# A change to a kernel

A Trainium2 kernel in raw Bass. Each change is traced through the code before it is run; then its result is given, and at the end why.

## The inputs

The reference program's inputs, by name, type and shape:

~~~text
x: float32 [8, 128, 128]
ctx_768: float32 [8, 128, 96]
L0_xattn_Wv: float32 [64, 128]
L0_xattn_bv: float32 [64]
L0_xattn_Wt: float32 [64, 96]
L0_xattn_bt: float32 [64]
L0_ffn_w_gate: float32 [384, 128]
L0_ffn_w_up: float32 [384, 128]
L0_ffn_w_down: float32 [128, 384]
L1_xattn_Wq: float32 [128, 1024]
L1_xattn_Wk: float32 [96, 1024]
L1_xattn_Wv: float32 [96, 1024]
L1_xattn_Wout: float32 [1024, 128]
L1_xattn_bout: float32 [128]
L1_ffn_gate_w: float32 [128, 8]
L1_ffn_gate_b: float32 [8]
L1_ffn_w1: float32 [8, 128, 512]
L1_ffn_b1: float32 [8, 512]
L1_ffn_w2: float32 [8, 512, 128]
L1_ffn_b2: float32 [8, 128]
~~~

## The kernel

This version passes the check below. Parts that the changes do not touch are left out, as marked.

~~~python
import concourse.bass as bass
from concourse import mybir
from contextlib import ExitStack
def xattn_ffn_two_layers(nc, x, ctx_768, L0_xattn_Wv, L0_xattn_bv, L0_xattn_Wt, L0_xattn_bt, L0_ffn_w_gate,
                         L0_ffn_w_up, L0_ffn_w_down, L1_xattn_Wq, L1_xattn_Wk, L1_xattn_Wv, L1_xattn_Wout,
                         L1_xattn_bout, L1_ffn_gate_w, L1_ffn_gate_b, L1_ffn_w1, L1_ffn_b1, L1_ffn_w2,
                         L1_ffn_b2, out):
    fp32, fp32r, u32 = mybir.dt.float32, mybir.dt.float32r, mybir.dt.uint32
    ALU, ACT, AX = mybir.AluOpType, mybir.ActivationFunctionType, mybir.AxisListType
    P = 128
    NB, S, D = x.shape
    C = ctx_768.shape[2]
    T = NB * S
    HALF = T // 2
    CH = NB // 2
# ... lines 16 to 19 left out
    NH = L1_xattn_Wq.shape[1] // P
    DH = P
    NE, _, F1 = L1_ffn_w1.shape
    FC1 = F1 // P
# ... lines 24 to 36 left out
    with es:
        def sb(name, shape, dt=fp32):
            return es.enter_context(nc.sbuf_tensor(name, shape, dt))
        def sem(name):
            return es.enter_context(nc.semaphore(name))
        ident = sb("ident", [P, P])
# ... lines 43 to 47 left out
        xs = sb("xs", [P, NB, D])
        xn = sb("xn", [P, NB, D])
        xnT = sb("xnT", [P, T])
        xnT_hi = sb("xnT_hi", [P, T], fp32r)
        xnT_lo = sb("xnT_lo", [P, T], fp32r)
# ... lines 53 to 60 left out
        ctxT = sb("ctxT", [C, T])
        ctxT_hi = sb("ctxT_hi", [C + 1, T], fp32r)
        ctxT_lo = sb("ctxT_lo", [C, T], fp32r)
        wv0 = sb("wv0", [HD, D])
        wt0 = sb("wt0", [HD, C])
        bv0 = sb("bv0", [HD, 1])
        bt0 = sb("bt0", [HD, 1])
        wT0 = sb("wT0", [P, 2, HD])
        nsq = sb("nsq", [P, 2, NB])
        rn = sb("rn", [P, 2, NB])
        NWB = 3 * FC0 * NBLK
        wf = sb("wf", [P, 3, FC0 * NBLK, BLK])
        wf_s = sb("wf_s", [P, NWB])
        wf_rs = sb("wf_rs", [P, NWB])
# ... lines 75 to 82 stand in the diff
        BW = D + 1
        Bh = sb("Bh", [C + 1, NH, BW])
        Acur_hi = sb("Acur_hi", [D, 2, C], fp32r)
        Acur_lo = sb("Acur_lo", [D, 2, C], fp32r)
        qT_hi = sb("qT_hi", [C + 1, 2, T], fp32r)
        qT_lo = sb("qT_lo", [C, 2, T], fp32r)
        tmax = sb("tmax", [P, NB])
        Z = sb("Z", [P, C + CH], fp32r)
        rsum = sb("rsum", [P, 2, CH])
        O = sb("O", [C + 1, 2, HALF])
        P_hi = sb("P_hi", [P, NB, HALF], fp32r)
        P_lo = sb("P_lo", [P, NB, HALF], fp32r)
        R = sb("R", [P, 9 * T])
        gw = sb("gw", [D, NE])
        gb = sb("gb", [1, NE])
        b1n = sb("b1n", [NE * FC1, P])
        b1T = sb("b1T", [P, NE * FC1])
        b1cur = sb("b1cur", [P, 2, FC1])
        w1 = sb("w1", [D, NE, F1])
# ... lines 102 to 107 stand in the diff
        topi = sb("topi", [P, NB, 8], u32)
        topf = sb("topf", [P, NB, 8])
        iota_i = sb("iota_i", [P, NE], mybir.dt.int32)
        iota_f = sb("iota_f", [P, NE])
        dtop = sb("dtop", [P, NB])
        etop = sb("etop", [P, NB])
        g01 = sb("g01", [P, 2, NB])
        gate_a = sb("gate_a", [P, NB, NE])
# ... lines 116 to 122 stand in the diff
        A32 = R[:, 7 * T:7 * T + NH * C].rearrange("p (h c) -> p h c", h=NH)
        hT = R[:, 8 * T:8 * T + 2 * (D + 2 * C)].rearrange("p (a c) -> p a c", a=2)
# ... lines 125 to 130 stand in the diff
        ld = {n: sem("ld_" + n) for n in ("x0", "x1", "ctx", "w0", "wf", "watt", "wout", "small", "w1", "w2")}
        const_step, const_ready = sem("const_step"), sem("const_ready")
        dve_done, act_done, pool_done = sem("dve_done"), sem("act_done"), sem("pool_done")
        var_ready, rstd_ready, xn_ready = sem("var_ready"), sem("rstd_ready"), sem("xn_ready")
        xT_ps, xT_ready, xT_hi_ready, xT_lo_ready = sem("xT_ps"), sem("xT_ready"), sem("xT_hi_ready"), sem("xT_lo_ready")
        ctxT_ps, ctxT_ready, ctxT_lo_ready = sem("ctxT_ps"), sem("ctxT_ready"), sem("ctxT_lo_ready")
        wT0_ps, wT0_ready = sem("wT0_ps"), sem("wT0_ready")
        t_ps, t_ready, v_ps, v_ready = sem("t_ps"), sem("t_ready"), sem("v_ps"), sem("v_ready")
        nsq_ps, nsq_ready, rn_pow, rn_ready = sem("nsq_ps"), sem("nsq_ready"), sem("rn_pow"), sem("rn_ready")
        rt_ps, dots_ps, cos_used = sem("rt_ps"), sem("dots_ps"), sem("cos_used")
        hT_ps, hT_ready, AB_ps, AB_ready, A_lo_ready = (sem("hT_ps"), sem("hT_ready"), sem("AB_ps"), sem("AB_ready"),
                                                        sem("A_lo_ready"))
        wq_ready, wfT_ps, wfT_ready = sem("wq_ready"), sem("wfT_ps"), sem("wfT_ready")
        am_ready, amT_ps, gmax_read = sem("am_ready"), sem("amT_ps"), sem("gmax_read")
        raw_ps, raw_ready, xq_ready = sem("raw_ps"), sem("raw_ready"), sem("xq_ready")
        ng_ready, sig_ready, no_ready, down_ps, x_added = (sem("ng_ready"), sem("sig_ready"), sem("no_ready"),
                                                           sem("down_ps"), sem("x_added"))
        Acur_ready, q_ps, q_hi_ready, q_lo_ready = sem("Acur_ready"), sem("q_ps"), sem("q_hi_ready"), sem("q_lo_ready")
        max_ps, max_read, z_ready, z_ps, mrow_ready = (sem("max_ps"), sem("max_read"), sem("z_ready"), sem("z_ps"),
                                                       sem("mrow_ready"))
        st_ps, exp_ready, pv_ps, o_ready = sem("st_ps"), sem("exp_ready"), sem("pv_ps"), sem("o_ready")
        y_ps, rs_ready, y_added = sem("y_ps"), sem("rs_ready"), sem("y_added")
        bout_ps, bout_added = sem("bout_ps"), sem("bout_added")
        b1T_ps, b1T_ready, logit_ps, logit_read = sem("b1T_ps"), sem("b1T_ready"), sem("logit_ps"), sem("logit_read")
        dtop_ready, etop_ready, gates_ready, gT_ps, gT_ready, b2_ps = (
            sem("dtop_ready"), sem("etop_ready"), sem("gates_ready"), sem("gT_ps"), sem("gT_ready"), sem("b2_ps"))
# ... lines 157 to 165 stand in the diff
        FIRST_MAX_BANKS = (2, 3, 5, 7)
        Z_AT = 6
        O_AT = 3
        Y_AT = 5
        assert sum(MAX_AT) == 2 * CH and len(MAX_AT) == NB and LAG <= O_AT < Y_AT
        HI_DVE = (0, 2, 4, 6)
# ... lines 172 to 177 stand in the diff
                sp.dma_start(dst, src).then_inc(s, 16)
            for h in range(2):
                load(xs[:, h * CH:(h + 1) * CH, :], x[h * CH:(h + 1) * CH].rearrange("b s d -> s b d"), ld[f"x{h}"])
            load(wt0[:, :], L0_xattn_Wt, ld["w0"])
            load(wv0[:, :], L0_xattn_Wv, ld["w0"])
            load(bt0[:, :], L0_xattn_bt.rearrange("(h o) -> h o", o=1), ld["w0"])
            load(bv0[:, :], L0_xattn_bv.rearrange("(h o) -> h o", o=1), ld["w0"])
            for i, w in enumerate((L0_ffn_w_gate, L0_ffn_w_up)):
                load(wf[:, i, :, :].rearrange("p (c n) k -> p c (n k)", c=FC0),
                     w.rearrange("(c p) d -> p c d", p=P), ld["wf"])
            load(wf[:, 2, :, :].rearrange("p n k -> p (n k)"), L0_ffn_w_down, ld["wf"])
            load(wout[:, :, :], L1_xattn_Wout.rearrange("(h j) d -> j h d", j=DH), ld["wout"])
            load(bout[:, :], L1_xattn_bout.rearrange("(o d) -> o d", o=1), ld["small"])
            load(gw[:, :], L1_ffn_gate_w, ld["small"])
# ... lines 192 to 202 stand in the diff
        @block.gpsimd
        def _(pool):
            nc.gpsimd.memset(ident[:, :], 0.0)
            nc.gpsimd.memset(ones[:, :], 1.0)
            nc.gpsimd.memset(magic[:, :], MAGIC)
            nc.gpsimd.memset(minus_half[:, :], -0.5)
            nc.gpsimd.memset(base_e[:, :], E1)
            nc.gpsimd.memset(ctx_hi[:, :, C:C + 1].bitcast(fp32), 1.0)
            nc.gpsimd.memset(ctx_lo[:, :, C:CW].bitcast(fp32), 0.0)
            nc.gpsimd.memset(Z[:, :].bitcast(fp32), 0.0)
            nc.gpsimd.memset(A_hi[:, NH, :].bitcast(fp32), 0.0)
            nc.gpsimd.memset(A_lo[:, NH, :].bitcast(fp32), 0.0)
            nc.gpsimd.iota(iota_i[:, :], [[1, NE]], base=0, channel_multiplier=0).then_inc(const_step, 1)
            pool.wait_ge(const_step, 1)
            nc.gpsimd.affine_select(out=ident[:, :], in_=ident[:, :], compare_op=ALU.not_equal, fill=1.0, base=0,
                                    pattern=[[-1, P]], channel_multiplier=1).then_inc(const_ready, 1)
            def rstd_pow(k):
                b = slice(0, NB) if k < 2 else slice((k % 2) * CH, (k % 2 + 1) * CH)
# ... lines 221 to 230 left out
            pool.wait_ge(ld["ctx"], 16)
            nc.gpsimd.tensor_copy(ctx_hi[:, :, 0:C], ctx[:, :, :]).then_inc(ctx_split, 1)
            pool.wait_ge(ctx_split, 1)
            nc.gpsimd.tensor_tensor(out=ctx_lo[:, :, 0:C], in0=ctx[:, :, :], in1=ctx_hi[:, :, 0:C].bitcast(fp32),
                                    op=ALU.subtract).then_inc(ctx_split, 1)
            rstd_pow(1)
            pool.wait_ge(AB_ready, NH)
            nc.gpsimd.tensor_tensor(out=A_lo[:, 0:NH, :], in0=A32, in1=A_hi[:, 0:NH, :].bitcast(fp32),
                                    op=ALU.subtract).then_inc(A_lo_ready, 1)
            def stage_A(h, buf):
                src_hi = A_hi[:, bass.ds(h, 1), :].rearrange("p o c -> p (o c)").bitcast(fp32)
                src_lo = A_lo[:, bass.ds(h, 1), :].rearrange("p o c -> p (o c)").bitcast(fp32)
                nc.gpsimd.tensor_copy(Acur_hi[:, buf, :], src_hi)
                nc.gpsimd.tensor_copy(Acur_lo[:, buf, :], src_lo).then_inc(Acur_ready, 1)
# ... lines 245 to 257 stand in the diff
                n = NB * u + t
                if t in HI_DVE:
                    pool.wait_ge(p_hi_dve, len(HI_DVE) * u + HI_DVE.index(t) + 1)
                else:
                    pool.wait_ge(exp_ready, n + 1)
                nc.gpsimd.tensor_tensor(out=P_lo[:, t, :], in0=E[:, t, :], in1=P_hi[:, t, :].bitcast(fp32),
                                        op=ALU.subtract).then_inc(p_lo_pool, 1)
            def head(h, buf, stage=True):
                for f in range(2):
                    for t in LO_POOL:
                        if f == 0 and t == LO_POOL[2] and stage:
                            pool.wait_ge(q_ps, 2 * h + 2)
                        exp_lo(2 * h + f, t)
                        if f == 0 and t == LO_POOL[2] and stage:
                            stage_A(h + 2, buf)
            head(0, 0)
            with pool.Fori(0, NH // 2 - 1) as i:
                head(2 * i + 1, 1)
                head(2 * i + 2, 0)
# ... lines 277 to 285 stand in the diff
            def transpose_half(k, h, bank):
                for j in range(CH):
                    pe.wait_ge(xn_ready, NB * k + CH * h + j + 1)
                    i = tr(ps[:, bank, j * P:(j + 1) * P], xn[:, CH * h + j, :], ident[:, :])
                i.then_inc(xT_ps, 1)
            pe.wait_ge(const_ready, 1)
            pe.wait_ge(ld["ctx"], 16)
            for b in range(NB):
                i = tr(ps[0:C, b // CH, (b % CH) * P:(b % CH + 1) * P], ctx[:, b, :], ident[:, :])
                if b % CH == CH - 1:
                    i.then_inc(ctxT_ps, 1)
            pe.wait_ge(ld["w0"], 64)
            tr(ps[0:C, 2, 0:HD], wt0[:, :], ident[0:HD, 0:HD])
            tr(ps[0:D, 2, HD:2 * HD], wv0[:, :], ident[0:HD, 0:HD]).then_inc(wT0_ps, 1)
            pe.wait_ge(wT0_ready, 1)
            for h in range(2):
                pe.wait_ge(ctxT_ready, h + 1)
                mm(ps[0:HD, 3 + h, :], wT0[0:C, 0, :], ctxT[:, h * HALF:(h + 1) * HALF], start=True, stop=True
# ... lines 304 to 306 left out
            def squared_norms(i, sq, bank):
                for b in range(NB):
                    j = mm(ps[:, bank, b:b + 1], sq[:, b * P:(b + 1) * P], ones[0:HD, 0:1],
# ... lines 310 to 312 left out
            for h in range(2):
                pe.wait_ge(xT_ready, h + 1)
                mm(ps[0:HD, 3 + h, :], wT0[:, 1, :], xnT[:, h * HALF:(h + 1) * HALF], start=True, stop=True
# ... lines 316 to 319 left out
            for b in range(NB):
                i = mm(ps[:, 5 + b // CH, (b % CH) * P:(b % CH + 1) * P], vT[:, b * P:(b + 1) * P],
# ... lines 322 to 331 left out
            pe.wait_ge(ld["watt"], 48)
            pe.wait_ge(ld["wout"], 16)
            def head_transposes(h):
# ... lines 335 to 337 left out
                cols = slice(h * DH, (h + 1) * DH)
                tr(ps[:, bank, 0:D], wq[:, cols], ident[:, :])
                tr(ps[:, bank, D:D + C], wk[:, cols], ident[0:C, 0:C])
                tr(ps[:, bank, D + C:D + 2 * C], wv[:, cols], ident[0:C, 0:C]).then_inc(hT_ps, 1)
            def head_products(h):
# ... lines 343 to 345 left out
                else:
                    pe.wait_ge(AB_ready, h - 1)
# ... lines 348 to 357 left out
            pe.wait_ge(AB_ready, NH)
# ... lines 359 to 364 left out
            pe.wait_ge(ld["small"], 80)
            tr(ps[:, 7, 0:NE * FC1], b1n[:, :], ident[0:NE * FC1, 0:NE * FC1]).then_inc(b1T_ps, 1)
            pe.wait_ge(b1T_ready, 1)
# ... lines 368 to 403 left out
            mm(ps[:, 4, 0:D], ones[0:1, :], bout[:, :], start=True, stop=True).then_inc(bout_ps, 1)
            def project(head, f, hb):
                if f == 0:
                    pe.wait_ge(Acur_ready, head + 1)
                cols = slice(f * HALF, (f + 1) * HALF)
# ... lines 409 to 411 left out
                mm(o, Acur_lo[:, hb, :], xnT_hi[:, cols], start=False, stop=True).then_inc(q_ps, 1)
# ... lines 413 to 429 left out
            def score_tile(u, f, hb, t, first=False):
# ... lines 431 to 438 left out
                mm(o, ctxT_lo[:, k], qT_hi[0:C, hb, q], start=False, stop=True).then_inc(st_ps, 1)
            def output_chunk(u, f, t):
                if t in LO_DVE:
                    pe.wait_ge(p_lo_dve, len(LO_DVE) * u + LO_DVE.index(t) + 1)
                else:
                    pe.wait_ge(p_lo_pool, len(LO_POOL) * u + LO_POOL.index(t) + 1)
# ... lines 445 to 447 left out
                mm(o, ctx_hi[:, t, :], P_lo[:, t, :], start=False, stop=(t == NB - 1)).then_inc(pv_ps, 1)
# ... lines 449 to 489 left out
            for n in range(2 * CH):
                max_tile(0, 0, 0, n, first=True)
# ... lines 492 to 496 left out
            unit(0, 0, 0, 0, first=True)
            unit(1, 0, 1, 0, second=True)
            with pe.Fori(0, NH // 2 - 1) as i:
                for k in range(4):
                    unit(4 * i + 2 + k, 2 * i + 1 + k // 2, k % 2, (k // 2 + 1) % 2)
            unit(2 * NH - 2, NH - 1, 0, 1, n_next=1)
            unit(2 * NH - 1, NH - 1, 1, 1, n_next=0)
            for t in range(NB - LAG, NB):
                output_chunk(2 * NH - 1, 1, t)
            transpose_half(3, 0, 7)
            project_out(2 * NH - 1, NH - 1, 1)
            def router():
                pe.wait_ge(xT_ready, 6)
                pe.wait_ge(xT_lo_ready, 3)
                for b in range(NB):
                    o = ps[:, 7, b * NE:(b + 1) * NE]
                    mm(o, xnT[:, b * P:(b + 1) * P], gw[:, :], start=True, stop=False)
                    i = mm(o, ones[0:1, :], gb[:, :], start=False, stop=True)
                i.then_inc(logit_ps, 1)
            def transpose_gates():
                pe.wait_ge(gates_ready, 1)
                for b in range(NB):
                    i = tr(ps[0:NE, 6 + b // CH, (b % CH) * P:(b % CH + 1) * P], gates[:, b, :], ident[:, :])
# ... lines 520 to 533 stand in the diff
                o = ps[:, s % 4, :]
# ... lines 535 to 580 stand in the diff
            def link(ins):
                count[0] += 1
                ins.then_inc(act_done, 1)
                act.wait_ge(act_done, count[0])
            act.dma_start(ctx[:, :, :], ctx_768.rearrange("b s c -> s b c")).then_inc(ld["ctx"], 16)
            act.dma_start(wq[:, :], L1_xattn_Wq).then_inc(ld["watt"], 16)
            act.dma_start(wk, L1_xattn_Wk).then_inc(ld["watt"], 16)
            act.dma_start(wv, L1_xattn_Wv).then_inc(ld["watt"], 16)
            def cols(h):
                return slice(h * HALF, (h + 1) * HALF)
            act.wait_ge(const_ready, 1)
            af(ident_r[:, :], ident[:, :], ACT.Copy).then_inc(ident_r_ready, 1)
            for h in range(2):
                act.wait_ge(ctxT_ps, h + 1)
                af(ctxT[:, cols(h)], ps[0:C, h, :], ACT.Copy)
                af(ctxT_hi[0:C, cols(h)], ps[0:C, h, :], ACT.Copy).then_inc(ctxT_ready, 1)
            act.wait_ge(wT0_ps, 1)
            af(wT0[0:C, 0, :], ps[0:C, 2, 0:HD], ACT.Copy)
            af(wT0[:, 1, :], ps[:, 2, HD:2 * HD], ACT.Copy).then_inc(wT0_ready, 1)
            def with_bias(src_ps, bias, dst, dst_sq, ready):
                for h in range(2):
                    act.wait_ge(src_ps, h + 1)
                    af(dst[:, cols(h)], ps[0:HD, 3 + h, :], ACT.Identity, bias=bias[:, 0:1])
                    af(dst_sq[:, cols(h)], ps[0:HD, 3 + h, :], ACT.Square, bias=bias[:, 0:1]).then_inc(ready, 1)
            def evacuate_xT(k, bank, plain=True):
                for h in range(2):
                    act.wait_ge(xT_ps, 2 * k + h + 1)
                    af(xnT[:, cols(h)], ps[:, bank + h, :], ACT.Copy).then_inc(xT_ready, 1)
# ... lines 609 to 611 left out
            def keep_products(h):
                act.wait_ge(AB_ps, h + 1)
                bank = (2, 7)[h % 2]
                af(A32[:, h, :], ps[:, bank, 0:C], ACT.Copy)
                af(A_hi[:, h, :], ps[:, bank, 0:C], ACT.Copy)
                af(Bh[0:C, h, 0:D], ps[0:C, bank, P:P + D], ACT.Copy).then_inc(AB_ready, 1)
            for h in range(NH):
# ... lines 619 to 621 left out
                af(hT[:, h % 2, :], ps[:, 3 + h % 2, 0:D + 2 * C], ACT.Copy).then_inc(hT_ready, 1)
# ... lines 623 to 625 left out
            for w in range(3):
                act.wait_ge(wfT_ps, w + 1)
                af(wfT[:, w * FC0:(w + 1) * FC0, :], chunks((3, 4, 2)[w], FC0), ACT.Copy).then_inc(wfT_ready, 1)
            act.wait_ge(b1T_ps, 1)
            af(b1T[:, :], ps[:, 7, 0:NE * FC1], ACT.Copy).then_inc(b1T_ready, 1)
            evacuate_xT(1, 5)
            for j in range(4 * FC0):
                act.wait_ge(raw_ps, j + 1)
                dst = (g_raw, u_raw)[j // (2 * FC0)]
                af(dst[:, j // 2 % FC0, cols(j % 2)], ps[:, j % 5, :], ACT.Copy).then_inc(raw_ready, 1)
            def first_quant_step(k, t):
                af(t, t, ACT.Identity, bias=magic[:, 0:1], scale=qs[:, k, 1:2]).then_inc(vq_ready, 1)
            act.wait_ge(A_lo_ready, 1)
            for c in range(FC0):
                act.wait_ge(ng_ready, c + 1)
                af(sig[:, c, :], g_raw[:, c, :], ACT.Sigmoid, scale=qs[:, 1, 0:1]).then_inc(sig_ready, 1)
# ... lines 642 to 649 left out
            def split_xT(k, h, bank):
                act.wait_ge(xT_ps, 2 * k + h + 1)
                af(xnT_hi[:, cols(h)], ps[:, bank, :], ACT.Copy).then_inc(xT_hi_ready, 1)
                if k == 3:
                    af(xnT[:, cols(h)], ps[:, bank, :], ACT.Copy).then_inc(xT_ready, 1)
            nc.scalar.preload_act_table(ACT.Exp)
            split_xT(2, 0, 0)
            def queries_hi(u, f, hb):
                act.wait_ge(q_ps, u + 1)
                af(qT_hi[0:C, hb, cols(f)], ps[0:C, 6, :], ACT.Copy).then_inc(q_hi_ready, 1)
            def max_row(u, f, hb):
                act.wait_ge(z_ps, u + 1)
                af(qT_hi[C:C + 1, hb, cols(f)], ps[C:C + 1, 7, :], ACT.Copy).then_inc(mrow_ready, 1)
            def take_output(u, f):
                act.wait_ge(pv_ps, NB * (u + 1))
                af(O[:, f, :], ps[0:CW, 4 + f, :], ACT.Copy).then_inc(o_ready, 1)
            def unit(u, f, hb, first=False, n_next=2):
                for t in range(NB):
                    act.wait_ge(st_ps, NB * u + t + 1)
                    if not first:
                        act.wait_ge(pv_ps, NB * (u - 1) + t + 1)
                    i = af(E[:, t, :], ps[:, t % 2, :], ACT.Exp, scale=SM_SCALE)
                    if t in HI_ACT:
                        i = af(P_hi[:, t, :], ps[:, t % 2, :], ACT.Exp, scale=SM_SCALE)
# ... lines 674 to 676 left out
                    if t == O_AT and not first:
# ... lines 678 to 684 left out
            unit(0, 0, 0, first=True)
            unit(1, 1, 0)
            with act.Fori(0, NH // 2 - 1) as i:
                for k in range(4):
                    unit(4 * i + 2 + k, k % 2, (k // 2 + 1) % 2)
            unit(2 * NH - 2, 0, 1, n_next=1)
            unit(2 * NH - 1, 1, 1, n_next=0)
            nc.scalar.preload_act_table(ACT.Gelu)
# ... lines 693 to 708 stand in the diff
            act.wait_ge(gT_ps, 1)
# ... lines 710 to 720 stand in the diff
            v, count = nc.vector, [0]
            def link(ins):
                count[0] += 1
                ins.then_inc(dve_done, 1)
                dve.wait_ge(dve_done, count[0])
            def cols(h):
                return slice(h * HALF, (h + 1) * HALF)
            def chunk_stats(h):
                for b in range(h * CH, (h + 1) * CH):
                    i = v.bn_stats(bstat[:, b, :], xs[:, b, :])
                return i
            def layer_norm_stats(h=None):
                b0, b1 = (0, NB) if h is None else (h * CH, (h + 1) * CH)
# ... lines 734 to 736 left out
                v.tensor_scalar(var_eps[:, b0:b1], mv[:, b0:b1, 1], LN_EPS, None, ALU.add).then_inc(var_ready, 1)
            def half(t, h):
                return t[:, h * CH:(h + 1) * CH, :]
            def layer_norm(k, h=None):
                dve.wait_ge(rstd_ready, k + 1 if h is None else 2 * k + h - 1)
                for b in range(NB) if h is None else range(h * CH, (h + 1) * CH):
                    i = v.tensor_scalar(xn[:, b, :], xs[:, b, :], mv[:, b, 0:1], rstd[:, b:b + 1], ALU.subtract,
                                        ALU.mult)
                    i.then_inc(xn_ready, 1)
            v.memset(ctxT_hi[C:C + 1, :].bitcast(fp32), 1.0)
            v.memset(Bh[0:C, :, D:BW], 0.0)
            v.memset(Bh[C:C + 1, :, 0:D], 0.0)
            v.memset(Bh[C:C + 1, :, D:BW], 1.0)
            for h in range(2):
                dve.wait_ge(ld[f"x{h}"], 16)
# ... lines 752 to 755 left out
            for h in range(2):
                dve.wait_ge(ctxT_ready, h + 1)
                v.tensor_tensor(ctxT_lo[:, cols(h)], ps[0:C, h, :], ctxT_hi[0:C, cols(h)].bitcast(fp32),
                                ALU.subtract).then_inc(ctxT_lo_ready, 1)
            dve.wait_ge(ld["wf"], 48)
# ... lines 761 to 769 left out
            v.tensor_tensor(w3, w3, per_block(wf_s), ALU.mult).then_inc(wq_ready, 1)
# ... lines 771 to 824 left out
            for h in range(2):
                link(first_quant_step(0, half(xn, h)))
                second_quant_step(half(xn, h)).then_inc(xq_ready, 1)
# ... lines 828 to 883 left out
            second_quant_step(sig[:, :, cols(0)]).then_inc(no_ready, 1)
            dve.wait_ge(vq_ready, 2 * FC0)
            second_quant_step(sig[:, :, cols(1)]).then_inc(no_ready, 1)
# ... lines 887 to 890 left out
            def split_xT(k, h, bank):
# ... lines 892 to 894 left out
                v.tensor_tensor(xnT_lo[:, cols(h)], ps[:, bank, :], xnT_hi[:, cols(h)].bitcast(fp32),
                                ALU.subtract).then_inc(xT_lo_ready, 1)
# ... lines 897 to 906 left out
            def queries_lo(u, f, hb):
                dve.wait_ge(q_hi_ready, u + 1)
                v.tensor_tensor(qT_lo[:, hb, cols(f)], ps[0:C, 6, :], qT_hi[0:C, hb, cols(f)].bitcast(fp32),
                                ALU.subtract).then_inc(q_lo_ready, 1)
            def tile_max(u, n, first=False):
                dve.wait_ge(max_ps, 2 * CH * u + n + 1)
                v.tensor_reduce(tmax[:, n:n + 1], ps[:, FIRST_MAX_BANKS[n % 4] if first else 2 + n % 2, :], AX.X, ALU.max).then_inc(max_read, 1)
# ... lines 914 to 919 left out
            def split_exp(u, t):
# ... lines 921 to 923 left out
                if t in HI_DVE:
                    v.tensor_copy(P_hi[:, t, :], E[:, t, :]).then_inc(p_hi_dve, 1)
                if t in LO_DVE:
                    v.tensor_tensor(P_lo[:, t, :], E[:, t, :], P_hi[:, t, :].bitcast(fp32),
                                    ALU.subtract).then_inc(p_lo_dve, 1)
            def add_head(u, f):
# ... lines 930 to 933 left out
                v.reciprocal(rsum[:, f, CH - 1:CH], y_last[:, D:BW]).then_inc(rs_ready, 1)
# ... lines 935 to 940 left out
            def unit(u, f, hb, first=False, n_next=2):
                n_max = 0
                for t in range(NB):
# ... lines 944 to 953 left out
                    if t == Y_AT + 1 and not first:
# ... lines 955 to 961 left out
            for n in range(2 * CH):
                tile_max(0, n, first=True)
            join_tiles(0, first=True)
            queries_lo(1, 1, 0)
            dve.wait_ge(bout_ps, 1)
            v.tensor_tensor(xs[:, :, :], xs[:, :, :],
                            ps[:, 4, 0:D].rearrange("p (o d) -> p o d", o=1).to_broadcast([P, NB, D]), ALU.add
                            ).then_inc(bout_added, 1)
            unit(0, 0, 0, first=True)
            dve.wait_ge(bout_added, 1)
            unit(1, 1, 0)
            with dve.Fori(0, NH // 2 - 1) as i:
                for k in range(4):
                    unit(4 * i + 2 + k, k % 2, (k // 2 + 1) % 2)
            unit(2 * NH - 2, 0, 1, n_next=1)
            unit(2 * NH - 1, 1, 1, n_next=0)
            layer_norm(3, 0)
            add_head(2 * NH - 1, 1)
            dve.wait_ge(y_added, 2 * NH)
            link(chunk_stats(1))
# ... lines 982 to 988 stand in the diff
                i = v.max(top[:, b, :], logit[:, b, :])
            link(i)
            for b in range(NB):
                i = v.max_index(topi[:, b, :], top[:, b, :], logit[:, b, :])
# ... lines 993 to 998 stand in the diff
            link(v.tensor_tensor(g01[:, 1, :], etop[:, :], g01[:, 0, :], ALU.mult))
            def along_e(a):
                return a.rearrange("p (b o) -> p b o", o=1).to_broadcast([P, NB, NE])
            iota_b = iota_f[:, :].rearrange("p (o e) -> p o e", o=1).to_broadcast([P, NB, NE])
            for j, g in ((0, gate_a), (1, gate_b)):
# ... lines 1004 to 1047 stand in the diff
_OUTS = [((8, 128, 128), 'float32')]
def kernel(**inputs):
    import numpy as _np
    import concourse.bacc as _bacc
    from concourse import mybir as _mybir
    from concourse.bass_utils import run_bass_kernel_spmd as _run
    nc = _bacc.Bacc("TRN2", target_bir_lowering=False, num_devices=1)
    arrays, args = {}, []
    for name in _INS:
        a = _np.ascontiguousarray(inputs[name])
        arrays[f"in_{name}_dram"] = a
        args.append(nc.dram_tensor(f"in_{name}_dram", a.shape, _mybir.dt.from_np(a.dtype), kind="ExternalInput").ap())
    for i, (shape, dtype) in enumerate(_OUTS):
        dt = _mybir.dt.from_np(_np.dtype(dtype))
        args.append(nc.dram_tensor(f"out_{i}_dram", shape, dt, kind="ExternalOutput").ap())
    xattn_ffn_two_layers(nc, *args)
    r = _run(nc, [arrays], core_ids=[0])
    got = tuple(r.results[0][f"out_{i}_dram"] for i in range(len(_OUTS)))
    return got[0]
~~~

## The check

Each version is built for the chip and then run in the instruction-level simulator with its race detector on. The run must end, and the outputs must be finite and agree with the reference within bounds. A version can fail by a data race, a semaphore race, a deadlock, NaN or inf, wrong values, a read of memory that it has not written, or a refusal by the build. The simulator fills memory that was never written with NaN and refuses most reads of bytes that still belong to an earlier tile. The race detector takes semaphore waits and drains, with what follows from them, as order. Queue order serves between TensorE's matmuls and transposes, except in the row-tile case below; on another engine it does not order a compute instruction's write after an earlier compute instruction's read, whatever the distance. It also counts as data races, when nothing orders them, two engines on one PSUM bank and 32-partition quadrant, reads included; two matmuls from different row tiles of one tiling mode into one bank and quadrant; and two Pool instructions in which different Q7 cores both read or both write the same 16 partitions, the cores being counted from each operand's start partition. A wait on an engine's compute instruction covers its earlier compute instructions. Most reads of SBUF or PSUM bytes last written under another tensor's name are refused, padding included.

## Change 1, to the kernel above

~~~diff
--- before.py
+++ after.py
@@ -75,8 +75,6 @@
         wfT = sb("wfT", [P, 3 * FC0, P])
         amax = sb("amax", [P, 8, 4])
         qs = sb("qs", [P, 8, 8])
-        wq = sb("wq", [D, NH * DH])
-        wout = sb("wout", [DH, NH, D])
         bout = sb("bout", [1, D])
         A_hi = sb("A_hi", [D, NH + 1, C], fp32r)
         A_lo = sb("A_lo", [D, NH + 1, C], fp32r)
@@ -102,6 +100,8 @@
         w2 = sb("w2", [P, NE, FC1, D])
         w1_hi = sb("w1_hi", [D, 2, F1], fp32r)
         w1_lo = sb("w1_lo", [D, 2, F1], fp32r)
+        w2_hi = sb("w2_hi", [P, 2, FC1 * D], fp32r)
+        w2_lo = sb("w2_lo", [P, 2, FC1 * D], fp32r)
         b2 = sb("b2", [NE, D])
         logit = sb("logit", [P, NB, NE])
         top = sb("top", [P, NB, 8])
@@ -116,7 +116,11 @@
         gate_b = sb("gate_b", [P, NB, NE])
         gates = sb("gates", [P, NB, NE])
         E = R[:, 0:NB * HALF].rearrange("p (n t) -> p n t", n=NB)
-        hid = E
+        gate_rows = R[:, 4 * T:6 * T].rearrange("p (a t) -> p a t", a=2)
+        moeT = R[:, 6 * T:7 * T]
+        term = R[:, 7 * T:8 * T]
+        wq = w1[:, 0:2, :].rearrange("p a f -> p (a f)")
+        wout = w1[:, 2:4, :].rearrange("p a f -> p (a f)").rearrange("p (h d) -> p h d", h=NH)
         wk, wv = R[0:C, 0:NH * DH], R[0:C, NH * DH:2 * NH * DH]
         vT, vsq, tT, tsq = (R[0:HD, (2 + i) * T:(3 + i) * T] for i in range(4))
         cosr = R[:, 6 * T:7 * T].rearrange("p (b d) -> p b d", b=NB)
@@ -125,6 +129,7 @@
         g_raw, u_raw, sig = (R[:, i * FC0 * T:(i + 1) * FC0 * T].rearrange("p (c t) -> p c t", c=FC0)
                              for i in range(3))
         gatesT = ctxT[0:NE, :]
+        gates_dram = nc.dram_tensor("gates_dram", [NE, T], fp32).ap()
         ps = es.enter_context(nc.psum_tensor("ps", [P, 8, HALF], fp32))
         def chunks(bank, n=CH):
             return ps[:, bank, 0:n * P].rearrange("p (b d) -> p b d", b=n)
@@ -157,9 +162,14 @@
         p_hi_dve, p_lo_dve, p_lo_pool = sem("p_hi_dve"), sem("p_lo_dve"), sem("p_lo_pool")
         ctx_split, ident_r_ready, inv_ready, vq_ready, stats_in = (sem("ctx_split"), sem("ident_r_ready"),
                                                                    sem("inv_ready"), sem("vq_ready"), sem("stats_in"))
-        w_split, hid_ps, hid_ready, ey_ps, ey_added = (sem("w_split"), sem("hid_ps"), sem("hid_ready"), sem("ey_ps"),
-                                                        sem("ey_added"))
-        out_stored = sem("out_stored")
+        w_split, w1_hi_ready, w1_lo_ready, w2_hi_ready, w2_lo_ready = (
+            sem("w_split"), sem("w1_hi_ready"), sem("w1_lo_ready"), sem("w2_hi_ready"), sem("w2_lo_ready"))
+        hid_ps, hid_ready, hid_hi_dve, hid_lo_dve, hid_lo_pool = (
+            sem("hid_ps"), sem("hid_ready"), sem("hid_hi_dve"), sem("hid_lo_dve"), sem("hid_lo_pool"))
+        gates_stored = sem("gates_stored")
+        gate_row = [sem(f"gate_row{i}") for i in range(2)]
+        ey_ps, term_ready, moe_init, moe_added = sem("ey_ps"), sem("term_ready"), sem("moe_init"), sem("moe_added")
+        moe_ps, out_ready, out_stored = sem("moe_ps"), sem("out_ready"), sem("out_stored")
         block = es.enter_context(nc.Block())
         LAG = 3
         MAX_AT = [1, 1, 2, 1, 2, 1, 0, 0]
@@ -172,6 +182,15 @@
         LO_DVE = (3, 7)
         HI_ACT = tuple(t for t in range(NB) if t not in HI_DVE)
         LO_POOL = tuple(t for t in range(NB) if t not in LO_DVE)
+        NT = 2 * FC1
+        HID_HI_DVE = (0, 2, 4, 6)
+        HID_LO_POOL = (1, 5)
+        HID_LO_DVE = tuple(s for s in range(NT) if s not in HID_LO_POOL)
+        assert NT == NB
+        def hid_split(e, s):
+            if s in HID_LO_POOL:
+                return hid_lo_pool, len(HID_LO_POOL) * e + HID_LO_POOL.index(s) + 1
+            return hid_lo_dve, len(HID_LO_DVE) * e + HID_LO_DVE.index(s) + 1
         @block.sync
         def _(sp):
             def load(dst, src, s):
@@ -192,11 +211,20 @@
             load(gb[:, :], L1_ffn_gate_b.rearrange("(o d) -> o d", o=1), ld["small"])
             load(b1n[:, :], L1_ffn_b1.rearrange("e (c p) -> (e c) p", p=P), ld["small"])
             load(b2[:, :], L1_ffn_b2, ld["small"])
-            load(w1[:, :, :], L1_ffn_w1.rearrange("e d f -> d e f"), ld["w1"])
             for e in range(NE):
                 load(w2[:, e, :, :], L1_ffn_w2[e].rearrange("(c p) d -> p c d", p=P), ld["w2"])
-            for h in range(2):
-                sp.wait_ge(ey_added, 2 * (NE - 1) + h + 2)
+            sp.wait_ge(AB_ready, NH)
+            load(w1[:, :, :], L1_ffn_w1.rearrange("e d f -> d e f"), ld["w1"])
+            sp.wait_ge(gT_ready, 1)
+            sp.dma_start(gates_dram[:, :], gatesT).then_inc(gates_stored, 16)
+            sp.wait_ge(gates_stored, 16)
+            for e in range(NE):
+                if e >= 2:
+                    sp.wait_ge(term_ready, 2 * (e - 1))
+                sp.dma_start(gate_rows[:, e % 2, :], gates_dram[e:e + 1, :].to_broadcast([P, T])
+                             ).then_inc(gate_row[e % 2], 16)
+            for h in range(2):
+                sp.wait_ge(out_ready, h + 1)
                 sp.dma_start(out[h * CH:(h + 1) * CH].rearrange("b s d -> s b d"), xs[:, h * CH:(h + 1) * CH, :]
                              ).then_inc(out_stored, 16)
             sp.wait_ge(out_stored, 32)
@@ -245,13 +273,17 @@
             pool.wait_ge(A_lo_ready, 1)
             stage_A(0, 0)
             stage_A(1, 1)
-            pool.wait_ge(b1T_ready, 1)
+            pool.wait_ge(ld["w1"], 16)
+            pool.wait_ge(ld["w2"], 16 * NE)
+            w2_first = w2[:, 0:2, :, :].rearrange("p e c d -> p e (c d)")
             nc.gpsimd.tensor_copy(b1cur[:, :, :].rearrange("p a c -> p (a c)"), b1T[:, 0:2 * FC1])
-            pool.wait_ge(ld["w1"], 16)
-            nc.gpsimd.tensor_copy(w1_hi[:, :, :], w1[:, 0:2, :]).then_inc(w_split, 1)
+            nc.gpsimd.tensor_copy(w1_hi[:, :, :], w1[:, 0:2, :])
+            nc.gpsimd.tensor_copy(w2_hi[:, :, :], w2_first).then_inc(w_split, 1)
             pool.wait_ge(w_split, 1)
             nc.gpsimd.tensor_tensor(out=w1_lo[:, :, :], in0=w1[:, 0:2, :], in1=w1_hi[:, :, :].bitcast(fp32),
-                                    op=ALU.subtract).then_inc(w_split, 1)
+                                    op=ALU.subtract)
+            nc.gpsimd.tensor_tensor(out=w2_lo[:, :, :], in0=w2_first, in1=w2_hi[:, :, :].bitcast(fp32), op=ALU.subtract
+                                    ).then_inc(w_split, 1)
             rstd_pow(2)
             rstd_pow(3)
             def exp_lo(u, t):
@@ -277,9 +309,61 @@
             head(NH - 1, 1, stage=False)
             rstd_pow(4)
             rstd_pow(5)
+            def hidden_lo(e, s):
+                if s in HID_HI_DVE:
+                    pool.wait_ge(hid_hi_dve, len(HID_HI_DVE) * e + HID_HI_DVE.index(s) + 1)
+                else:
+                    pool.wait_ge(hid_ready, NT * e + s + 1)
+                nc.gpsimd.tensor_tensor(out=P_lo[:, s, :], in0=E[:, s, :], in1=P_hi[:, s, :].bitcast(fp32),
+                                        op=ALU.subtract).then_inc(hid_lo_pool, 1)
+            def w1_low(e, buf):
+                pool.wait_ge(w1_hi_ready, e - 1)
+                nc.gpsimd.tensor_tensor(out=w1_lo[:, buf, :], in0=w1[:, bass.ds(e, 1), :].rearrange("p o f -> p (o f)"),
+                                        in1=w1_hi[:, buf, :].bitcast(fp32), op=ALU.subtract).then_inc(w1_lo_ready, 1)
+            def w2_low(e, buf):
+                pool.wait_ge(w2_hi_ready, e - 1)
+                nc.gpsimd.tensor_tensor(out=w2_lo[:, buf, :],
+                                        in0=w2[:, bass.ds(e, 1), :, :].rearrange("p o c d -> p (o c d)"),
+                                        in1=w2_hi[:, buf, :].bitcast(fp32), op=ALU.subtract).then_inc(w2_lo_ready, 1)
+            def add_term(e, hf, first=False):
+                pool.wait_ge(term_ready, 2 * e + hf + 1)
+                if first:
+                    pool.wait_ge(moe_init, hf + 1)
+                else:
+                    pool.wait_ge(moe_added, 2 * e + hf - 1)
+                c = slice(hf * HALF, (hf + 1) * HALF)
+                nc.gpsimd.tensor_tensor(out=moeT[:, c], in0=term[:, c], in1=moeT[:, c], op=ALU.add
+                                        ).then_inc(moe_added, 1)
+            def expert(e, buf, last=False):
+                if not last:
+                    w1_low(e + 1, 1 - buf)
+                for s in range(NT):
+                    if s in HID_LO_POOL:
+                        hidden_lo(e, s)
+                    if s == 0:
+                        add_term(e - 1, 0)
+                    if s == FC1:
+                        add_term(e - 1, 1)
+                        if not last:
+                            w2_low(e + 1, 1 - buf)
+            hidden_lo(0, HID_LO_POOL[0])
             pool.wait_ge(dtop_ready, 1)
             nc.gpsimd.tensor_tensor(out=etop[:, :], in0=base_e[:, :], in1=dtop[:, :], op=ALU.pow
                                     ).then_inc(etop_ready, 1)
+            hidden_lo(0, HID_LO_POOL[1])
+            hidden_lo(1, HID_LO_POOL[0])
+            w1_low(2, 0)
+            add_term(0, 0, first=True)
+            hidden_lo(1, HID_LO_POOL[1])
+            add_term(0, 1, first=True)
+            w2_low(2, 0)
+            with pool.Fori(0, NE // 2 - 2) as i:
+                expert(2 * i + 2, 0)
+                expert(2 * i + 3, 1)
+            expert(NE - 2, 0)
+            expert(NE - 1, 1, last=True)
+            add_term(NE - 1, 0)
+            add_term(NE - 1, 1)
         @block.tensor
         def _(pe):
             mm, tr = nc.tensor.matmul, nc.tensor.transpose
@@ -520,14 +604,16 @@
                 i.then_inc(gT_ps, 1)
             def gate_bias():
                 pe.wait_ge(gT_ready, 1)
-                for b in range(NB):
-                    i = mm(ps[:, 6 + b // CH, (b % CH) * P:(b % CH + 1) * P], gatesT[:, b * P:(b + 1) * P], b2[:, :],
-                           start=True, stop=True)
-                i.then_inc(b2_ps, 1)
-            def hidden_tile(e, buf, s, first=False):
+                for h in range(2):
+                    mm(ps[:, 6 + h, :], b2[:, :], gatesT[:, h * HALF:(h + 1) * HALF], start=True, stop=True
+                       ).then_inc(b2_ps, 1)
+            def hidden_tile(e, buf, s, first=False, second=False):
                 hf, c = s // FC1, s % FC1
                 if s == 0:
-                    pe.wait_ge(w_split, 2 if first else 2 * e)
+                    if first:
+                        pe.wait_ge(w_split, 2)
+                    elif not second:
+                        pe.wait_ge(w1_lo_ready, e - 1)
                 if not (first and s < 4):
                     pe.wait_ge(hid_ready, 2 * FC1 * e + s - 3)
                 f, t = slice(c * P, (c + 1) * P), slice(hf * HALF, (hf + 1) * HALF)
@@ -535,46 +621,53 @@
                 mm(o, w1_hi[:, buf, f], xnT_hi[:, t], start=True, stop=False)
                 mm(o, w1_hi[:, buf, f], xnT_lo[:, t], start=False, stop=False)
                 mm(o, w1_lo[:, buf, f], xnT_hi[:, t], start=False, stop=True).then_inc(hid_ps, 1)
-            def expert_out(e, hf, j, bank_read=None):
-                if j == 0:
-                    pe.wait_ge(hid_ready, 2 * FC1 * e + FC1 * (hf + 1))
-                    if bank_read is not None:
-                        pe.wait_ge(ey_added, bank_read)
-                for c in range(FC1):
-                    i = mm(ps[:, 4 + hf, j * P:(j + 1) * P], hid[:, hf * FC1 + c, j * P:(j + 1) * P],
-                           w2[:, bass.ds(e, 1), c, :].rearrange("p o d -> p (o d)"), start=(c == 0), stop=(c == FC1 - 1))
-                if j == CH - 1:
-                    i.then_inc(ey_ps, 1)
-            def expert(e, buf, reads=None):
-                for s in range(2 * FC1):
-                    hidden_tile(e, buf, s)
+            def output_tile(e, buf, s, first=False, second=False):
+                hf, c = s // FC1, s % FC1
+                pe.wait_ge(*hid_split(e, s))
+                if s == 0 and not (first or second):
+                    pe.wait_ge(w2_lo_ready, e - 1)
+                if c == 0 and not first:
+                    pe.wait_ge(term_ready, 2 * (e - 1) + hf + 1)
+                o, w = ps[:, 4 + hf, :], slice(c * D, (c + 1) * D)
+                mm(o, w2_hi[:, buf, w], P_hi[:, s, :], start=(c == 0), stop=False)
+                mm(o, w2_lo[:, buf, w], P_hi[:, s, :], start=False, stop=False)
+                mm(o, w2_hi[:, buf, w], P_lo[:, s, :], start=False, stop=(c == FC1 - 1)).then_inc(ey_ps, 1)
+            def expert(e, buf, second=False):
+                for s in range(NT):
+                    hidden_tile(e, buf, s, second=second)
                     if s < FC1:
-                        expert_out(e - 1, 1, s, 2 * (e - 1) + 1 if reads is None else reads[0])
+                        output_tile(e - 1, 1 - buf, s + FC1, first=second)
                     else:
-                        expert_out(e, 0, s - FC1, 2 * e if reads is None else reads[1])
-                    if reads is not None and s == FC1 - 1:
+                        output_tile(e, buf, s - FC1, second=second)
+                    if second and s == FC1 - 1:
                         transpose_gates()
-                    if reads is not None and s == FC1 + 1:
                         gate_bias()
-            pe.wait_ge(ld["w2"], 16 * NE)
             pe.wait_ge(xT_lo_ready, 3)
             pe.wait_ge(exp_ready, 2 * NH * NB)
             pe.wait_ge(max_read, 2 * NH * 2 * CH)
             for s in range(FC1):
                 hidden_tile(0, 0, s, first=True)
             transpose_half(3, 1, 6)
-            for j in range(CH):
-                expert_out(0, 0, j)
+            output_tile(0, 0, 0, first=True)
+            output_tile(0, 0, 1, first=True)
             router()
+            output_tile(0, 0, 2, first=True)
+            output_tile(0, 0, 3, first=True)
             pe.wait_ge(xT_lo_ready, 4)
-            for s in range(FC1, 2 * FC1):
-                hidden_tile(0, 0, s)
-            expert(1, 1, reads=(None, 1))
+            for s in range(FC1, NT):
+                hidden_tile(0, 0, s, first=True)
+            expert(1, 1, second=True)
             with pe.Fori(0, NE // 2 - 1) as i:
                 expert(2 * i + 2, 0)
                 expert(2 * i + 3, 1)
-            for j in range(CH):
-                expert_out(NE - 1, 1, j, 2 * (NE - 1) + 1)
+            for s in range(FC1, NT):
+                output_tile(NE - 1, 1, s)
+            pe.wait_ge(hid_ready, NT * NE)
+            for h in range(2):
+                pe.wait_ge(moe_added, 2 * (NE - 1) + h + 1)
+                for j in range(CH):
+                    i = tr(ps[:, h, j * P:(j + 1) * P], moeT[:, (h * CH + j) * P:(h * CH + j + 1) * P], ident[:, :])
+                i.then_inc(moe_ps, 1)
         @block.scalar
         def _(act):
             af, count = nc.scalar.activation, [0]
@@ -693,16 +786,18 @@
             take_output(2 * NH - 1, 1)
             split_xT(3, 0, 7)
             def hidden(e, buf, s, first=False):
-                hf, c = s // FC1, s % FC1
-                act.wait_ge(hid_ps, 2 * FC1 * e + s + 1)
-                if c == 0 and not first:
-                    act.wait_ge(ey_ps, 2 * (e - 1) + hf + 1)
-                af(hid[:, s, :], ps[:, s % 4, :], ACT.Gelu, bias=b1cur[:, buf, c:c + 1]
-                   ).then_inc(hid_ready, 1)
+                act.wait_ge(hid_ps, NT * e + s + 1)
+                if not first:
+                    act.wait_ge(ey_ps, NT * (e - 1) + s + 1)
+                bias = b1cur[:, buf, s % FC1:s % FC1 + 1]
+                i = af(E[:, s, :], ps[:, s % 4, :], ACT.Gelu, bias=bias)
+                if s not in HID_HI_DVE:
+                    i = af(P_hi[:, s, :], ps[:, s % 4, :], ACT.Gelu, bias=bias)
+                i.then_inc(hid_ready, 1)
             for s in range(FC1):
                 hidden(0, 0, s, first=True)
             split_xT(3, 1, 6)
-            for s in range(FC1, 2 * FC1):
+            for s in range(FC1, NT):
                 hidden(0, 0, s, first=True)
             for s in range(FC1):
                 hidden(1, 1, s)
@@ -710,11 +805,14 @@
             for h in range(2):
                 j = af(gatesT[:, cols(h)], ps[0:NE, 6 + h, :], ACT.Copy)
             j.then_inc(gT_ready, 1)
-            for s in range(FC1, 2 * FC1):
+            for h in range(2):
+                act.wait_ge(b2_ps, h + 1)
+                af(moeT[:, cols(h)], ps[:, 6 + h, :], ACT.Copy).then_inc(moe_init, 1)
+            for s in range(FC1, NT):
                 hidden(1, 1, s)
             with act.Fori(0, NE // 2 - 1) as i:
                 for buf in range(2):
-                    for s in range(2 * FC1):
+                    for s in range(NT):
                         hidden(2 * i + 2 + buf, buf, s)
         @block.vector
         def _(dve):
@@ -982,7 +1080,19 @@
             layer_norm_stats(1)
             split_xT(3, 0, 7)
             layer_norm(3, 1)
+            def split_hidden(e, s):
+                dve.wait_ge(hid_ready, NT * e + s + 1)
+                if s in HID_HI_DVE:
+                    v.tensor_copy(P_hi[:, s, :], E[:, s, :]).then_inc(hid_hi_dve, 1)
+                    dve.wait_ge(hid_hi_dve, len(HID_HI_DVE) * e + HID_HI_DVE.index(s) + 1)
+                if s in HID_LO_DVE:
+                    v.tensor_tensor(P_lo[:, s, :], E[:, s, :], P_hi[:, s, :].bitcast(fp32), ALU.subtract
+                                    ).then_inc(hid_lo_dve, 1)
+            for s in range(2):
+                split_hidden(0, s)
             split_xT(3, 1, 6)
+            for s in range(2, FC1):
+                split_hidden(0, s)
             dve.wait_ge(logit_ps, 1)
             link(v.tensor_copy(logit[:, :, :].rearrange("p b e -> p (b e)"), ps[:, 7, 0:NB * NE]))
             for b in range(NB):
@@ -993,6 +1103,8 @@
             v.tensor_tensor(dtop[:, :], top[:, :, 1], top[:, :, 0], ALU.subtract).then_inc(dtop_ready, 1)
             link(v.tensor_copy(iota_f[:, :], iota_i[:, :]))
             link(v.tensor_copy(topf[:, :, :], topi[:, :, :]))
+            for s in range(FC1, FC1 + 2):
+                split_hidden(0, s)
             dve.wait_ge(etop_ready, 1)
             link(v.tensor_scalar(g01[:, 1, :], etop[:, :], 1.0, None, ALU.add))
             link(v.reciprocal(g01[:, 0, :], g01[:, 1, :]))
@@ -1004,44 +1116,54 @@
                 link(v.tensor_tensor(g[:, :, :], iota_b, topf[:, :, j:j + 1].to_broadcast([P, NB, NE]), ALU.is_equal))
                 link(v.tensor_tensor(g[:, :, :], g[:, :, :], along_e(g01[:, j, :]), ALU.mult))
             v.tensor_tensor(gates[:, :, :], gate_a[:, :, :], gate_b[:, :, :], ALU.add).then_inc(gates_ready, 1)
-            def add_expert(e, hf, before=None):
-                dve.wait_ge(ey_ps, 2 * e + hf + 1)
-                dve.wait_ge(ey_added, 2 * e + hf) if before is None else before and dve.wait_ge(ey_added, before)
-                for j in range(CH):
-                    b = hf * CH + j
-                    i = v.scalar_tensor_tensor(out=xs[:, b, :], in0=chunks(4 + hf)[:, j, :],
-                                               scalar=gates[:, b, bass.ds(e, 1)], in1=xs[:, b, :], op0=ALU.mult,
-                                               op1=ALU.add)
-                i.then_inc(ey_added, 1)
-            def split_w1(e, buf):
-                dve.wait_ge(hid_ready, 2 * FC1 * (e - 1))
+            for s in range(FC1 + 2, NT):
+                split_hidden(0, s)
+            def weigh(e, buf, hf, k, first=False):
+                dve.wait_ge(ey_ps, NT * e + FC1 * (hf + 1))
+                if hf == 0:
+                    dve.wait_ge(gate_row[buf], 16 * k)
+                if not first:
+                    dve.wait_ge(moe_added, 2 * (e - 1) + hf + 1)
+                v.tensor_tensor(term[:, cols(hf)], ps[:, 4 + hf, :], gate_rows[:, buf, cols(hf)], ALU.mult
+                                ).then_inc(term_ready, 1)
+            def w1_high(e, buf):
+                dve.wait_ge(hid_ready, NT * (e - 1))
                 v.tensor_copy(b1cur[:, buf, :], b1T[:, bass.ds(FC1 * e, FC1)])
-                src = w1[:, bass.ds(e, 1), :].rearrange("p o f -> p (o f)")
-                v.tensor_copy(w1_hi[:, buf, :], src).then_inc(w_split, 1)
-                dve.wait_ge(w_split, 2 * e - 1)
-                v.tensor_tensor(w1_lo[:, buf, :], src, w1_hi[:, buf, :].bitcast(fp32), ALU.subtract
-                                ).then_inc(w_split, 1)
-            dve.wait_ge(ld["w1"], 16)
-            dve.wait_ge(gates_ready, 1)
-            split_w1(2, 0)
-            add_expert(0, 0, before=0)
-            add_expert(0, 1, before=0)
-            dve.wait_ge(ey_added, 2)
-            dve.wait_ge(b2_ps, 1)
-            for h in range(2):
-                i = v.tensor_tensor(half(xs, h), chunks(6 + h), half(xs, h), ALU.add)
-            i.then_inc(ey_added, 1)
-            add_expert(1, 0, before=3)
-            split_w1(3, 1)
+                v.tensor_copy(w1_hi[:, buf, :], w1[:, bass.ds(e, 1), :].rearrange("p o f -> p (o f)")
+                              ).then_inc(w1_hi_ready, 1)
+            def w2_high(e, buf):
+                dve.wait_ge(ey_ps, NT * (e - 1))
+                v.tensor_copy(w2_hi[:, buf, :], w2[:, bass.ds(e, 1), :, :].rearrange("p o c d -> p (o c d)")
+                              ).then_inc(w2_hi_ready, 1)
+            def expert(e, buf, k, last=False):
+                if not last:
+                    w1_high(e + 1, 1 - buf)
+                for s in range(NT):
+                    split_hidden(e, s)
+                    if s == 0:
+                        weigh(e - 1, 1 - buf, 0, k + buf)
+                    if s == FC1:
+                        weigh(e - 1, 1 - buf, 1, None)
+                        if not last:
+                            w2_high(e + 1, 1 - buf)
+            w1_high(2, 0)
+            for s in range(FC1 + 2):
+                split_hidden(1, s)
+            weigh(0, 0, 0, 1, first=True)
+            for s in range(FC1 + 2, NT):
+                split_hidden(1, s)
+            weigh(0, 0, 1, 1, first=True)
+            w2_high(2, 0)
             with dve.Fori(0, NE // 2 - 2) as i:
-                for k in range(2):
-                    add_expert(2 * i + 1 + k, 1)
-                    add_expert(2 * i + 2 + k, 0)
-                    split_w1(2 * i + 4 + k, k)
-            for e in range(NE - 2, NE):
-                add_expert(e - 1, 1)
-                add_expert(e, 0)
-            add_expert(NE - 1, 1)
+                expert(2 * i + 2, 0, i + 1)
+                expert(2 * i + 3, 1, i + 1)
+            expert(NE - 2, 0, NE // 2 - 1)
+            expert(NE - 1, 1, NE // 2 - 1, last=True)
+            weigh(NE - 1, 1, 0, NE // 2)
+            weigh(NE - 1, 1, 1, NE // 2)
+            for h in range(2):
+                dve.wait_ge(moe_ps, h + 1)
+                v.tensor_tensor(half(xs, h), chunks(h), half(xs, h), ALU.add).then_inc(out_ready, 1)
 _INS = ['x', 'ctx_768', 'L0_xattn_Wv', 'L0_xattn_bv', 'L0_xattn_Wt', 'L0_xattn_bt', 'L0_ffn_w_gate', 'L0_ffn_w_up',
         'L0_ffn_w_down', 'L1_xattn_Wq', 'L1_xattn_Wk', 'L1_xattn_Wv', 'L1_xattn_Wout', 'L1_xattn_bout',
         'L1_ffn_gate_w', 'L1_ffn_gate_b', 'L1_ffn_w1', 'L1_ffn_b1', 'L1_ffn_w2', 'L1_ffn_b2']
~~~

### Trace

1. Hunks in order.
 - Tiles: `wq` and `wout` become views of `w1`. `w2_hi`/`w2_lo` are new.
 - R views: `gate_rows` 4T:6T, `moeT` 6T:7T, `term` 7T:8T. `hid` goes; `gates_dram` is added.
 - Semaphores: the w1/w2/hid/gate/term/moe families are new; `ey_added` goes.
 - SP: the w1 load moves behind `AB_ready`, the gate-row broadcasts are added, and the out stores wait on `out_ready`.
 - Pool: `b1T_ready` is removed before the `b1cur` copy. The w2 split, low parts and `add_term` are added.
 - PE: `output_tile` uses banks 4 and 5, `gate_bias` banks 6 and 7, and the final transposes banks 0 and 1.
 - ACT: Gelu goes into `E` and `P_hi`, and `moeT` is seeded.
 - DVE: `split_hidden`, `weigh`, `w1_high`, `w2_high` and the final add.

2. Sizes. `assert NT == NB` and the output (8,128,128) give NB=8, FC1=4, F1=512, T=1024. `E` takes 8*512 = 4T columns, so it ends where `gate_rows` begins. `wout` holds 2*512 = 1024 columns, i.e. 8 heads of 128, and `wq` is the same size. The shapes fit with NH=8.

3. Can the w1 load overwrite `wq` or `wout` while PE still reads them? `sp.wait_ge(AB_ready, NH)` precedes it. `AB_ready` follows ACT's copy of each head's products, which waits on `AB_ps`. The printed `wq` reads are the head transposes, which feed those products. The `wout` read is in left-out lines; its natural place is the product, so nothing printed conflicts.

4. Who now orders Pool's read of `b1T`? The removed line is `pool.wait_ge(b1T_ready, 1)`. The read stays: `tensor_copy(b1cur..., b1T[:, 0:2 * FC1])`. The writer is ACT: `af(b1T[:, :], ps[:, 7, 0:NE * FC1], ACT.Copy).then_inc(b1T_ready, 1)`. Pool's preceding waits are `AB_ready` NH, `A_lo_ready` 1 (its own), `ld["w1"]` 16 and `ld["w2"]` 16*NE.
 - `ld["w2"]` comes from SP loads that wait for nothing on ACT.
 - `ld["w1"]` follows `AB_ready >= NH`. On ACT the last `keep_products` precedes the three `wfT` copies, which precede the `b1T` copy. A wait on a compute instruction of ACT covers earlier compute instructions of ACT, never later ones.
 - PE's transpose into bank 7 for `b1T` itself comes after `pe.wait_ge(AB_ready, NH)`, so the producer starts after the event that Pool relies on.

5. Could `rstd_pow(1)`, ahead of these waits, carry an edge? It serves layer norm 1, whose result ACT takes in `evacuate_xT(1, 5)`, placed after the `b1T` copy. Its body and the DVE lines before it are left out. No printed line makes it depend on the `b1T` copy. As the Trainium skill's architecture page says, engines run in parallel and synchronize only through semaphores, so the long w1 DMA supplies time but no order. On the printed lines the ACT write and the Pool read of `b1T` are unordered: a data race.

6. First expert trips: does bank 4 recycle without a cycle? PE `expert(1, 1, second=True)` at s=4 issues `hidden_tile(1,1,4)`, then `output_tile(1, 1, 0, second=True)`. There `c == 0 and not first` holds, so it waits `term_ready >= 2*(1-1)+0+1 = 1`. The first increment is DVE's `weigh(0, 0, 0, 1, first=True)`, which stands after `for s in range(FC1 + 2): split_hidden(1, s)`, so s runs 0..5. `split_hidden(1,5)` waits `hid_ready >= 14`. ACT's `hidden(1,1,5)` gives it after `hid_ps >= 14`, from `hidden_tile(1,1,5)`. PE issues that tile at s=5, behind the blocked `output_tile(1,1,0)`. The cycle closes: PE, DVE, ACT, PE. Every schedule that gets this far hangs.

7. Steady trips, had they been reached: DVE's `expert(e)` calls `weigh(e-1, ..., 0)` right after `split_hidden(e,0)`, before PE's s=4 wait, so no cycle there. Gate rows: e=2 waits `gate_row[0] >= 32` (k+buf = 2 when i=0), and e=1 waits 16 on row 1. SP refills a row only after `term_ready >= 2*(e-1)`, so each count has one meaning.

8. Reuse of `E`/`P_hi`: ACT waits `ey_ps >= NT*(e-1)+s+1`, and that output tile waited for `hid_split`, i.e. the low part that read both. This closes. `b1cur[buf]` is rewritten after `hid_ready >= NT*(e-1)`, when expert e-2 is finished, and reaches ACT through `w1_hi_ready`, `w1_lo_ready` and `hid_ps`.

9. `term` and `moeT`: `weigh` waits `moe_added` for the previous expert's same half; `add_term` waits `term_ready` and, first, `moe_init`. Pool touches only SBUF there; the PSUM read is on DVE. The final transposes wait for all `hid_ready` and for `moe_added` 2*(NE-1)+h+1. Operands are legal.

10. Weighing. Two faults stand: the unordered `b1T` access in Pool's preparation, before the attention loop, and the wait cycle in expert 1, long after it. The race is met first in execution, since both accesses run before any hidden tile. The forecast is a data race on `b1T`. The main alternative is that the hang is reported instead, if a left-out line orders `b1T` or if races are reported only after a finished run.

Verdict before the run: it fails with a data race (chance of passing: 2 in 100).

### Result

The version failed with a data race.

~~~text
RaceCondition: Single-core race (core 0)
READ(b1T) without proper synchronization with prior op WRITE(b1T) which is Activation instruction #57, but this READ is only synchronized with Activation instructions through #53.
Prior Instruction I-2273 : ACT Activation wait:S[b1T_ps]>=1 out=[dt.float32@b1T_set:[[32, 128], [1, 32]]] in=[dt.float32@ps_set+3584:[[4096, 128], [1, 32]], 0, 1, 0] func=ActivationFunctionType.Copy  update:S[b1T_ready]++1
Current Instruction I-137 :  PL TensorCopy wait:S[ld_w2]>=128 out=[dt.float32@b1cur_set:[[8, 128], [1, 8]]] in=[dt.float32@b1T_set:[[32, 128], [1, 8]]] 
~~~

## Trying a fix

Steps 4 and 5 found it: Pool's `b1cur` copy (I-137) reaches ACT only through #53, while the `b1T` write is #57. Pool needs the `b1T_ready` wait back. Step 6's separate hang needs `weigh(0, 0, 0, ...)` ahead of `split_hidden(1, 5)`.

~~~diff
--- before.py
+++ after.py
@@ -274,4 +274,5 @@
             stage_A(0, 0)
             stage_A(1, 1)
+            pool.wait_ge(b1T_ready, 1)
             pool.wait_ge(ld["w1"], 16)
             pool.wait_ge(ld["w2"], 16 * NE)
@@ -1148,8 +1149,8 @@
                             w2_high(e + 1, 1 - buf)
             w1_high(2, 0)
-            for s in range(FC1 + 2):
+            for s in range(FC1 + 1):
                 split_hidden(1, s)
             weigh(0, 0, 0, 1, first=True)
-            for s in range(FC1 + 2, NT):
+            for s in range(FC1 + 1, NT):
                 split_hidden(1, s)
             weigh(0, 0, 1, 1, first=True)
~~~

The restored wait covers ACT's `b1T` write and needs nothing later from Pool. With s running 0..4, DVE needs only `hid_ready` 13, whose tile PE issues before it waits for `term_ready` 1, so the cycle opens. Gate rows follow `gT_ready`, raised before that Gelu. The remaining risk is an ordering hidden in left-out lines, or a second race in the expert loops; the printed chains close, so a pass is likely. Chance of passing: 84 in 100.

The patched version passed the check.

The run confirms the repair as a whole, simulated only and not on a chip. The restored wait gives Pool's read its real edge. Ending the first `split_hidden` loop at s=4 opens the second, printed cycle. Neither hunk ran alone, so the hang and its cure rest on the printed lines. Pool's copy and the splits behind it again wait for the `b1T` write; the w1 and w2 splits stay. Putting the same wait directly in front of the `b1cur` copy would also serve (not run).

## Why change 1 failed

The check's rule decides the race: a wait on an engine's compute instruction covers its earlier compute instructions, not later ones. Before the change, `pool.wait_ge(b1T_ready, 1)` stood directly in front of the retained read.

The second fault has its own rule: an increment that one engine waits for must not stand behind work that needs a later instruction of the waiting engine.

The Trainium skill's architecture page says that engines synchronize only through semaphores and that unsynchronized access is a real hazard. On a chip, Pool could therefore copy a stale bias; the w1 DMA would probably hide this most of the time (not run).

The trace in hindsight. The forecast was right. Step 4 decided it, and step 5 kept the finding against `rstd_pow(1)`, whose body is left out; the message settles that doubt. Step 3 rested on left-out `wout` reads.

Step 1 is false where it says "the w1/w2/hid/gate/term/moe families are new": `hid_ps` and `hid_ready` already stand in the removed lines, and `gates_ready` in the unchanged ones.

Step 6's second fault recounts correctly, with `hid_ready` 8+5+1 = 14 in the cycle. The patched version lacks it, because `range(FC1 + 1)` ends at s=4, which needs 13. The hang itself was not run: the race was reported first, and both faults were mended in one try.

To carry over. When a change moves or replaces waits in front of a retained read, name that read's writer and check that a remaining wait is signalled by the write itself or by something ordered after it, directly or through other engines, and not only by an instruction that stands before the write.
